# A change to a kernel

A Trainium2 kernel in raw Bass. Each change is traced through the code before it is run; then its result is given, and at the end why.

## The inputs

The reference program's inputs, by name, type and shape:

~~~text
x: float32 [32, 128, 128]
ctx_1024: float32 [32, 77, 128]
mask_Bx1xSxS2_ff1: float32 [32, 1, 128, 77]
L0_attn_Wq: float32 [128, 128]
L0_attn_Wk: float32 [128, 128]
L0_attn_Wv: float32 [128, 128]
L0_attn_Wo: float32 [128, 128]
L0_attn_gn_weight: float32 [128]
L0_attn_gn_bias: float32 [128]
L0_xattn_wq_w: float32 [128, 128]
L0_xattn_wq_b: float32 [128]
L0_xattn_wk_w: float32 [128, 128]
L0_xattn_wk_b: float32 [128]
L0_xattn_wv_w: float32 [128, 128]
L0_xattn_wv_b: float32 [128]
L0_xattn_wo_w: float32 [128, 128]
L0_xattn_wo_b: float32 [128]
L0_ffn_ln1_g: float32 [128]
L0_ffn_ln1_b: float32 [128]
L0_ffn_attn_w: float32 [128, 128]
L0_ffn_ln2_g: float32 [128]
L0_ffn_ln2_b: float32 [128]
L0_ffn_gate_w: float32 [8, 128]
L0_ffn_gate_proj: float32 [8, 512, 128]
L0_ffn_up_proj: float32 [8, 512, 128]
L0_ffn_down_proj: float32 [8, 128, 512]
L1_attn_W_write: float32 [128, 128]
L1_attn_W_read: float32 [128, 128]
L1_attn_decay: float32 []
L1_attn_log_alpha: float32 []
L1_xattn_Wq: float32 [128, 128]
L1_xattn_Wk: float32 [128, 128]
L1_xattn_Wv: float32 [128, 128]
L1_xattn_Wp: float32 [128, 128]
L1_xattn_bp: float32 [128]
L1_xattn_lq1: float32 [4]
L1_xattn_lk1: float32 [4]
L1_xattn_lq2: float32 [4]
L1_xattn_lk2: float32 [4]
L1_xattn_subln_w: float32 [8]
L1_ffn_Wg: float32 [8, 128]
L1_ffn_W1: float32 [8, 256, 128]
L1_ffn_W2: float32 [8, 128, 256]
L1_ffn_W3: float32 [8, 256, 128]
~~~

## The kernel

This version passes the check below. Parts that the changes do not touch are left out, as marked.

~~~python
import math
from collections import namedtuple
from contextlib import ExitStack
import concourse.bass as bass
import numpy as np
from concourse import mybir
F32 = mybir.dt.float32
F16 = mybir.dt.float16
BF16 = mybir.dt.bfloat16
I32 = mybir.dt.int32
ALU = mybir.AluOpType
ACT = mybir.ActivationFunctionType
AX = mybir.AxisListType
P = 128
EPS = 1e-5
def build(nc, D, out):
    NB, S, C = D["x_tok"].shape[1], D["x_T"].shape[2], D["x_T"].shape[0]
    SK = D["ctx_T"].shape[2]
    GB = 4
    NG = NB // GB
# ... lines 21 to 25 left out
    with ExitStack() as ctx:
        def sb(name, shape, dt=F32, scope=ctx):
            return scope.enter_context(nc.sbuf_tensor(name, shape, dt))
        def signal(name):
            return ctx.enter_context(nc.semaphore(name))
        ps = ctx.enter_context(nc.psum_tensor("ps", [P, 8, 512], F32))
# ... lines 32 to 80 left out
        def signals(stage, names):
            return namedtuple(stage, names)(*[signal(f"{stage}_{n}") for n in names.split()])
# ... lines 83 to 94 left out
        L = signals("load", "proj x_T0 x_T1 picks cols mats decay x_tok later moe0 mask moe1")
# ... lines 96 to 98 left out
        N = signals("ln", "stats aggr eps rstd")
        normed = signal("x_normalized")
        LN_AT = {"ret": 0, "x0": NG, "moe": 2 * NG, "fin": 4 * NG, "mem": 5 * NG, "x1": 6 * NG, "choice": 7 * NG}
        NORMED = {"ret": 0, "x0": NG, "fin": 2 * NG, "mem": 3 * NG, "x1": 4 * NG, "choice": 5 * NG}
# ... lines 103 to 155 left out
        R = signals("ret", "full7 free7 scored masked av y_copied ystat yaggr moments step root affine "
# ... lines 157 to 174 left out
        def ret_tensor(e):
            def project(G, which):
                n = 3 * G + which
                bank = 6 + n % 2
                if n >= 2:
                    e.wait_ge(R.free7, n - 1)
# ... lines 181 to 189 left out
                ins.then_inc(R.full7, 1)
            def scores(b):
# ... lines 192 to 195 left out
                e.wait_ge(R.free7, 3 * G + 2)
# ... lines 197 to 200 left out
                ins.then_inc(R.scored, 1)
            def values(b):
                G, i = divmod(b, GB)
                e.wait_ge(R.masked, 2 * b + 2)
                e.wait_ge(R.free7, 3 * G + 3)
# ... lines 206 to 245 left out
        def ret_vector(e):
# ... lines 247 to 252 left out
            for b in range(NB):
                e.wait_ge(R.scored, b + 1)
# ... lines 255 to 263 left out
            y_stats(NG - 1)
            e.wait_ge(R.ystat, NG)
            for b in range(NB):
                ins = e.bn_aggr(ymv[:, b, :], ystat[:, b, :])
            ins.then_inc(R.yaggr, 1)
            e.wait_ge(R.moments, 1)
            chain = Link(e, R.step)
            chain(e.tensor_copy(mean_h, ps[:, 6, 0:NB]))
            chain(e.tensor_tensor(delta, ymv[:, :, 0], mean_h, ALU.subtract))
            chain(e.tensor_tensor(dvar, delta, delta, ALU.mult))
            chain(e.tensor_tensor(dvar, dvar, ymv[:, :, 1], ALU.add))
            e.wait_ge(R.moments, 2)
            chain(e.tensor_scalar(v_h, ps[:, 6, 0:NB], EPS, None, ALU.add))
            e.wait_ge(R.root, 1)
            chain(e.reciprocal(r_tmp, r_tmp))
            e.wait_ge(L.cols, 16)
            chain(e.tensor_scalar(y_scale, r_tmp, col("gn_w"), None, ALU.mult))
            chain(e.tensor_tensor(delta, mean_h, y_scale, ALU.mult))
            chain(e.tensor_scalar(y_bias, delta, -1.0, col("gn_b"), ALU.mult, ALU.add))
            e.wait_ge(L.x_tok, 16)
            for G in range(NG + 1):
                if G < NG:
                    e.wait_ge(R.out, G + 1)
                    add_to_x(e, G, bank4(G % 3)).then_inc(R.added, 1)
                    e.wait_ge(R.added, G + 1)
                    layer_stats(e, LN_AT["ret"] + G, G, x_tile(G))
                if G >= 1:
                    normalize(e, LN_AT["ret"] + G - 1, G - 1, x_tile(G - 1), x_tile(G - 1)).then_inc(normed, 1)
        def ret_scalar(e):
            def project(G, which):
                n = 3 * G + which
                bank = 6 + n % 2
                s = G % 2
                e.wait_ge(R.full7, n + 1)
                if G >= 2:
                    e.wait_ge(R.av, GB * (G - 1))
                if which == 0:
                    for j in range(2):
                        ins = e.activation(qB[:, s, j, :], ps[:, bank, :], ACT.Copy, scale=picks[:, j:j + 1])
                elif which == 1:
                    ins = e.copy(kT[:, s, :], ps[:, bank, :])
                else:
                    for i in range(GB):
                        flat = vB[:, s, i, :, :, :].rearrange("p g j c -> p g (j c)")
                        dst = bass.AP(tensor=flat.tensor, offset=flat.offset,
                                      ap=[list(flat.ap[0]), [64, 4], [48, 2], [1, C // 8]])
                        ins = e.copy(dst, ps[:, bank, i * C:(i + 1) * C].rearrange("p (g j d) -> p g j d", g=4, j=2))
                ins.then_inc(R.free7, 1)
            def affine(G):
                for b in range(G * GB, (G + 1) * GB):
                    ins = e.activation(yT[:, b, :], yT[:, b, :], ACT.Identity, scale=y_scale[:, b:b + 1],
                                       bias=y_bias[:, b:b + 1])
                ins.then_inc(R.affine, 1)
            e.wait_ge(L.picks, 16)
            project(0, 0)
            project(0, 1)
            e.wait_ge(setup, VZERO)
            project(0, 2)
            for b in range(NB + 1):
                G, i = divmod(b, GB)
                if i == 0 and G >= 1:
                    e.wait_ge(R.av, b)
                    e.copy(yT[:, group(G - 1), :], bank4(4 + (G - 1) % 2)).then_inc(R.y_copied, 1)
                if i < 3 and G + 1 < NG:
                    project(G + 1, i)
            e.wait_ge(R.step, 5)
            e.activation(r_tmp, v_h, ACT.Sqrt).then_inc(R.root, 1)
            e.wait_ge(R.step, 9)
            affine(0)
            for G in range(NG + 2):
                if G + 1 < NG:
                    affine(G + 1)
                if G >= 2:
                    g = G - 2
                    e.wait_ge(xT_full, RENEWED["ret"] + g + 1)
                    e.copy(x_T[:, group(g), :], bank4(4 + g % 2)).then_inc(xT_free, 1)
        def ret_gpsimd(e):
            e.wait_ge(setup, HALF)
            for G in range(NG):
                layer_rstd(e, LN_AT["ret"] + G, G)
# ... lines 344 to 350 stand in the diff
        WIN, STEP = 27, 25
        c_qT = sb("x0_qT", [P, 2, GN], scope=x0_scope)
        c_kB = sb("x0_kB", [P, 2, 4, GB, SK], scope=x0_scope)
        c_V = sb("x0_V", [P, 2, 3, GB, C], scope=x0_scope)
        c_rep = sb("x0_ctx", [P, 2, GB, 3, P], scope=x0_scope)
        c_t = sb("x0_t", [P, 2, 8 * SK], scope=x0_scope)
        c_r = sb("x0_r", [P, 3, 8 * SK], scope=x0_scope)
# ... lines 358 to 363 stand in the diff
        c_shift = sb("x0_shift", [P, NB], scope=x0_scope)
        c_mask = sb("x0_mask", [P, NB, SK], scope=x0_scope)
        qbias = sb("x0_qbias", [P, 1], scope=x0_scope)
        kbias = sb("x0_kbias", [P, 4], scope=x0_scope)
        x0_scope.close()
        Q_FACTOR = 1.0 / (NEG * math.sqrt(8.0))
        NU = 2 * NB
        X_LAST = NB + 7
        def jobs7(b):
            G, i = divmod(b, GB)
            jobs = ((("q", G + 1), ("k", G + 1)), (("V0", G + 1), ("V1", G + 1)), (("out", G - 1), ("V2", G + 1)),
                    (("renew", G - 2), None))[i]
            made = ("q", "k", "V0", "V1", "V2")
            return [job if job and (0 < job[1] < NG if job[0] in made else 0 <= job[1] < NG) else None for job in jobs]
        USE7 = {(what, 0): n for n, what in enumerate(("q", "k", "V0", "V1", "V2"))}
        for b_ in range(X_LAST):
# ... lines 380 to 386 stand in the diff
                if n:
                    e.wait_ge(X.free7, n)
                if what == "q":
                    ins = e.matmul(ps[:, 7, :], W("x0_q"), x_T[:, group(G), :], start=True, stop=True)
                elif what == "k":
                    ins = e.matmul(ps[:, 7, 0:GB * SK], W("x0_k"), ctx_T[:, group(G), :], start=True, stop=True)
                elif what in ("V0", "V1", "V2"):
                    if what == "V0":
                        e.wait_ge(x0_in[G % 2], 16 * (G // 2 + 1))
                    for i in range(GB):
                        ins = e.matmul(ps[:, 7, i * C:(i + 1) * C], c_rep[:, G % 2, i, int(what[1]), :], W("x0_v"),
                                       start=True, stop=True)
                elif what == "out":
                    e.wait_ge(X.cT, 2 * G + 2)
                    for i in range(GB):
                        ins = e.matmul(ps[:, 7, i * C:(i + 1) * C], c_cT[:, G % 2, i * S:(i + 1) * S], W("x0_o"),
                                       start=True, stop=True)
                else:
                    e.wait_ge(normed, NORMED["x0"] + G + 1)
                    ins = turn(e, 7, x_tile(G))
                ins.then_inc(X.full7, 1)
            def scores(u):
                b, half = divmod(u, 2)
                G, i = divmod(b, GB)
                if u >= 2:
                    e.wait_ge(X.sc_free, u - 1)
                if half == 0 and i == 0:
                    e.wait_ge(X.free7, USE7["k", G] + 1)
                for g in (2 * half, 2 * half + 1):
                    ins = e.matmul(ps[:, g, 0:4 * SK].rearrange("p (j k) -> p j k", j=4),
                                   c_qT[32 * g:32 * g + 32, G % 2, i * S:(i + 1) * S],
                                   c_kB[32 * g:32 * g + 32, G % 2, :, i, :], start=True, stop=True)
                ins.then_inc(X.scored, 1)
            def turn_shifted(u):
                e.wait_ge(X.soft, u + 1)
                if u:
                    e.wait_ge(X.exped, u)
                for n in range(2):
                    for T in range(3):
                        ins = e.transpose(ps[:, 4 + n, T * S:(T + 1) * S],
                                          c_d[:, u % 2, T, 4 * n:4 * n + 4, :].rearrange("p j k -> p (j k)"), ident)
                ins.then_inc(X.turned, 1)
            def values(b):
                G, i = divmod(b, GB)
                e.wait_ge(X.exped, 2 * b + 2)
# ... lines 432 to 438 stand in the diff
                        for g in range(4):
                            ch = slice(32 * g, 32 * g + 32)
                            ins = e.matmul(ps[ch, 6, at:at + S],
                                           xmask[:, 4 if T else 3, ch] if summing else c_V[:, G % 2, T, i, ch],
                                           c_pT[:, b % 2, g, T, :], start=T == 0, stop=T == 2)
                ins.then_inc(X.val_full, 1)
            e.wait_ge(L.later, LATER)
            job7("q", 0)
            job7("k", 0)
            keep_busy(e, 3, 16)
            scores(0)
            scores(1)
            for what in ("V0", "V1", "V2"):
                job7(what, 0)
            for b in range(X_LAST):
                first, second = jobs7(b)
                if 0 <= 2 * b - 1 < NU:
                    turn_shifted(2 * b - 1)
                if first:
                    job7(*first)
                if b + 1 < NB:
                    scores(2 * b + 2)
                    scores(2 * b + 3)
                if 0 <= b - 1 < NB:
                    values(b - 1)
                if b < NB:
# ... lines 465 to 470 stand in the diff
                e.wait_ge(X.scored, u + 1)
                e.tensor_tensor(c_t[:, u % 2, :].rearrange("p (g j k) -> p g j k", g=2, j=4),
                                ps[:, 2 * half:2 * half + 2, 0:4 * SK].rearrange("p g (j k) -> p g j k", j=4),
                                c_mask[:, b:b + 1, :].unsqueeze(1).broadcast_to([P, 2, 4, SK]),
                                ALU.mult).then_inc(X.sc_free, 1)
            def negative(u):
                e.wait_ge(X.sc_free, u + 1)
                if u >= 3:
                    e.wait_ge(X.soft, u - 2)
                e.scalar_tensor_tensor(c_r[:, u % 3, :], c_t[:, u % 2, :], 0.0, c_t[:, u % 2, :], ALU.is_equal,
                                       ALU.subtract).then_inc(X.negated, 1)
            def lowest(u):
                e.wait_ge(X.negated, u + 1)
                if u >= 2:
# ... lines 485 to 501 stand in the diff
                e.wait_ge(X.full7, n)
                add_to_x(e, G, bank4(7)).then_inc(X.free7, 1)
                e.wait_ge(X.free7, n)
                layer_stats(e, LN_AT["x0"] + G, G, x_tile(G))
            e.tensor_scalar(qbias[:, :], col("xq_b"), Q_FACTOR, None, ALU.mult).then_inc(X.init, 1)
            e.tensor_scalar(kbias[:, :], picks[:, 2:6], col("xk_b"), None, ALU.mult).then_inc(X.init, 1)
            e.wait_ge(L.mask, 16)
            for b in range(X_LAST):
                G, i = divmod(b, GB)
                m = b // 2 - 1
                paired = b % 2 == 1 and 0 <= m < NB // 2
                if b == GB:
                    e.wait_ge(L.mask, 32)
                if b < NB:
                    masked(2 * b)
                if 0 <= 2 * b - 1 < NU:
                    lowest(2 * b - 1)
                if paired:
# ... lines 520 to 527 stand in the diff
                    negative(2 * b + 1)
                if i == 2 and 0 <= G - 1 < NG:
                    add_up(G - 1)
        def x0_scalar(e):
            def job7(what, G):
                if what == "out":
                    return
                s = G % 2
                e.wait_ge(X.full7, USE7[what, G] + 1)
                if what == "q":
                    if G == 0:
                        e.wait_ge(X.init, 2)
                    if G >= 2:
                        e.wait_ge(X.scored, 2 * GB * (G - 1))
                    ins = e.activation(c_qT[:, s, :], ps[:, 7, :], ACT.Identity, scale=Q_FACTOR, bias=qbias[:, 0:1])
                elif what == "k":
                    if G >= 2:
                        e.wait_ge(X.scored, 2 * GB * (G - 1))
                    for j in range(4):
                        ins = e.activation(c_kB[:, s, j, :, :], ps[:, 7, 0:GB * SK].rearrange("p (b k) -> p b k", b=GB),
                                           ACT.Identity, scale=picks[:, 2 + j:3 + j], bias=kbias[:, j:j + 1])
                elif what in ("V0", "V1", "V2"):
                    if G == 0:
                        e.wait_ge(X.zeroed, 2)
                    if G >= 2:
                        e.wait_ge(X.val_full, GB * (G - 1))
                    for j in range(4):
                        rows_j = slice(32 * j, 32 * j + 32)
                        src = ps[rows_j, 7, :].rearrange("p (b g j d) -> p b g j d", b=GB, g=4, j=4)
                        dst = c_V[rows_j, s, int(what[1]), :, :].rearrange("p b (g j d) -> p b g j d", g=4, j=4)
                        ins = e.copy(dst[:, :, :, j, :], src[:, :, :, j, :])
                else:
                    ins = e.copy(x_T[:, group(G), :], bank4(7))
                ins.then_inc(X.free7, 1)
            def exponentials(u):
                b, half = divmod(u, 2)
                e.wait_ge(X.turned, u + 1)
                if b >= 2:
# ... lines 566 to 571 stand in the diff
                if G >= 2:
                    e.wait_ge(X.full7, USE7["out", G - 2] + 1)
                q0 = 2 * S * (m % 2)
                e.activation(c_cT[:, G % 2, q0:q0 + 2 * S], c_raw[:, m % 2, :, :].rearrange("p b q -> p (b q)"),
                             ACT.Identity, bias=col("xv_b")).then_inc(X.cT, 1)
            def normalized(G):
                e.wait_ge(X.shift, 2 * G + 2)
                for i in range(GB):
                    b = G * GB + i
                    ins = e.activation(x_tok[:, b, :], x_tok[:, b, :], ACT.Identity, scale=rstd[:, b:b + 1],
                                       bias=c_shift[:, b:b + 1])
                ins.then_inc(normed, 1)
            for what in ("q", "k", "V0", "V1", "V2"):
                job7(what, 0)
            for b in range(X_LAST):
                G, i = divmod(b, GB)
                first, second = jobs7(b)
# ... lines 589 to 599 stand in the diff
                    job7(*second)
        def x0_gpsimd(e):
            def windows(u):
                flat = c_r[:, u % 3, :]
                return bass.AP(tensor=flat.tensor, offset=flat.offset,
                               ap=[list(flat.ap[0]), [STEP, 3], [SK, 8], [1, WIN]])
            def shifted(u):
                e.wait_ge(X.peak, u + 1)
                if u >= 2:
                    e.wait_ge(X.turned, u - 1)
# ... lines 610 to 615 stand in the diff
                e.tensor_scalar(c_shift[:, group(G)], mv[:, group(G), 0], -1.0, None, ALU.mult).then_inc(X.shift, 1)
                e.wait_ge(N.rstd, at + 1)
                e.wait_ge(X.shift, 2 * G + 1)
                e.tensor_tensor(c_shift[:, group(G)], c_shift[:, group(G)], rstd[:, group(G)],
                                ALU.mult).then_inc(X.shift, 1)
            e.memset(c_d[:, :, :, :, :], 0.0).then_inc(X.zeroed, 1)
            e.memset(c_V[:, :, :, :, :], 0.0).then_inc(X.zeroed, 1)
            e.wait_ge(L.later, LATER)
            e.wait_ge(X.zeroed, 1)
            for b in range(X_LAST):
                G, i = divmod(b, GB)
                if 0 <= 2 * b - 1 < NU:
                    shifted(2 * b - 1)
                if i == 1 and G < NG:
                    e.tensor_tensor(x_tok[:, group(G), :], x_tok[:, group(G), :],
# ... lines 631 to 636 stand in the diff
            e.dma_start(c_mask[:, 0:GB, :], D["mask"][:, 0:GB, :]).then_inc(L.mask, 16)
            for G in range(2):
                e.dma_start(c_rep[:, G, :, :, :], D["ctx_win"][:, group(G), :, :]).then_inc(x0_in[G], 16)
            e.wait_ge(L.mask, 16)
            e.dma_start(c_mask[:, GB:, :], D["mask"][:, GB:, :]).then_inc(L.mask, 16)
            for G in range(NG - 2):
                e.wait_ge(X.full7, USE7["V2", G] + 1)
                e.dma_start(c_rep[:, G % 2, :, :, :], D["ctx_win"][:, group(G + 2), :, :]).then_inc(x0_in[G % 2], 16)
        def x0_left(e):
            e.wait_ge(X.free7, len(USE7))
        A_NAMES = ("nat_full nat_free split tr_full exped val_full sums_in val_free full2 free2 full3 free3 mT_full mT_free "
                   "keys z squares rms cN biased init lam rows_out sums_out")
        A, AB = second_life("x1", A_NAMES, R, R_END)
        a1_early = ExitStack()
        a_kT = sb("x1_kT", [P, GB, SK], scope=a1_early)
        a_kB = sb("x1_kB", [P, 2, GB, 8 * SK], scope=a1_early)
        a_V = sb("x1_V", [P, 2, 4, GB, C], scope=a1_early)
        a_part = sb("x1_parts", [P, 2, 4, 32], BF16, scope=a1_early)
        a_less = sb("x1_less", [P, 8 * SK], BF16, scope=a1_early)
        ctx_r = sb("x1_ctx", [P, 2, GB, 360], scope=a1_early)
        ident16 = sb("x1_ident16", [P, P], BF16, scope=a1_early)
        lw = sb("x1_lw", [P, 12], scope=a1_early)
        neg_lam = sb("x1_neg_lam", [P, 1], scope=a1_early)
        sub_w = sb("x1_sub_w", [P, 1], scope=a1_early)
        a1_scope = ExitStack()
        a_qT = sb("x1_qT", [P, 2, GN], scope=a1_scope)
        a_peak = sb("x1_peak", [P, 2, 4, 8], scope=a1_scope)
        a_rest = sb("x1_rest", [P, 2, 4, 8], scope=a1_scope)
        a_mT = sb("x1_mT", [P, 2, S], BF16, scope=a1_scope)
        a_pT = sb("x1_pT", [P, 2, 4, 5, S], scope=a1_scope)
        a_L = sb("x1_L", [P, 2, 2, S], scope=a1_scope)
        a_t = sb("x1_t", [P, 2, 2, S], scope=a1_scope)
        a_z = sb("x1_z", [P, 2, GN], scope=a1_scope)
        a_LL = sb("x1_LL", [P, 2, GN], scope=a1_scope)
        a_sq = sb("x1_sq", [P, GN], scope=a1_scope)
        a_e2 = sb("x1_e2", [P, GN], scope=a1_scope)
        a_rr = sb("x1_rr", [P, GN], scope=a1_scope)
        a_cN = sb("x1_cN", [P, GN], scope=a1_scope)
        a1_scope.close()
        ctx_in = [signal("ctx_even_landed"), signal("ctx_odd_landed")]
        LAM_INIT = 0.8 - 0.6 * math.exp(-0.3 * 4)
        T_ROWS = (P, P, P, P, 104)
        A_LAST = NB + 8
        def keys_of(table, g, T):
            return table[32 * g:32 * g + 32, P * T:P * T + T_ROWS[T]]
        def heads_of(table, att):
            first = table[:, 256 * att:256 * att + 256].rearrange("p (t j k) -> p j t k", t=2, j=4)
            return first, table[:, 512 + 52 * att:564 + 52 * att].rearrange("p (j k) -> p j k", j=4)
        QUERY_BANKS = (0, 1, 7)
        def misc_of(w):
            G, i = divmod(w, GB)
            jobs = ((("q", G + 1), ("V4", G)), (("V0", G + 1), ("out", G - 2)),
                    (("rms", G - 1), ("V1", G + 1)), (("renew", G - 2), ("k", G + 2)))[i]
            made = ("q", "k", "V0", "V1", "V4")
            return [(what, g) if (0 < g < NG if what in made else 0 <= g < NG) else None for what, g in jobs]
        def count_misc():
            uses = {2: {("V0", 0): 0, ("V4", 0): 1, ("q", 0): 2}, 3: {("k", 0): 0, ("V1", 0): 1}}
            before = {}
            for w in range(-1, A_LAST):
                before[w] = len(uses[2]), len(uses[3])
                for bank, job in zip((2, 3), misc_of(w)):
                    if job:
                        uses[bank][job] = len(uses[bank])
            return uses[2], uses[3], before
        USE2, USE3, MISC_BEFORE = count_misc()
        def bank_of(what, g):
            return 2 if (what, g) in USE2 else 3
        def filled(what, g):
            return A.full2 if (what, g) in USE2 else A.full3
        def emptied(what, g):
            return A.free2 if (what, g) in USE2 else A.free3
        def fills(what, g):
            return AB.full2 + USE2[what, g] if (what, g) in USE2 else AB.full3 + USE3[what, g]
        def empties(what, g):
            return AB.free2 + USE2[what, g] if (what, g) in USE2 else AB.free3 + USE3[what, g]
        def x1_tensor(e, early=None):
            def misc(w, what, g):
                bank = bank_of(what, g)
                e.wait_ge(emptied(what, g), empties(what, g))
                if 0 <= w < NB:
                    e.wait_ge(A.exped, AB.exped + 4 * w + 3)
# ... lines 718 to 756 left out
            def by_key(b, s, at, less):
# ... lines 758 to 763 left out
                if at == 0 and not less:
                    if n >= 2:
                        e.wait_ge(A.exped, AB.exped + n - 1)
# ... lines 767 to 802 left out
            def values(b, att, summing):
                G, i = divmod(b, GB)
                if att == 0 and summing == 0:
                    e.wait_ge(A.exped, AB.exped + 4 * b + 4)
                    for what in ("V0", "V1", "V4"):
                        e.wait_ge(emptied(what, G), empties(what, G) + 1)
                    if b:
                        e.wait_ge(A.val_free, AB.val_free + b)
# ... lines 811 to 819 left out
                if att == 1 and summing == 1:
                    ins.then_inc(A.val_full, 1)
            def turn_peaks(b):
                if b:
                    e.wait_ge(A.exped, AB.exped + 4 * b)
# ... lines 825 to 857 left out
        def x1_vector(e, early=None):
# ... lines 859 to 867 left out
            def values_of(what, G):
                src = bank4(bank_of(what, G))
                e.wait_ge(filled(what, G), fills(what, G) + 1)
                if G >= 2:
                    e.wait_ge(A.val_full, AB.val_full + GB * (G - 1))
# ... lines 873 to 880 left out
            def products(b):
                e.wait_ge(A.sums_in, AB.sums_in + b + 1)
# ... lines 883 to 885 left out
                e.scalar_tensor_tensor(a_t[:, b % 2, 1, :], ps[:, 6, 2 * S:3 * S], neg_lam[:, 0:1], a_L[:, b % 2, 0, :],
                                       ALU.mult, ALU.mult).then_inc(A.val_free, 1)
# ... lines 888 to 897 left out
            def add_up(G):
                e.wait_ge(A.biased, AB.biased + G + 1)
# ... lines 900 to 939 left out
        def x1_scalar(e, early=False):
            def misc(what, G):
# ... lines 942 to 949 left out
                elif what == "k":
                    if G:
                        e.wait_ge(A.keys, AB.keys + G)
                    e.copy(a_kT[:, :, :], src[:, 0:GB * SK].rearrange("p (b k) -> p b k", b=GB)).then_inc(
                        emptied(what, G), 1)
                else:
                    e.copy(x_T[:, group(G), :], bank4(bank_of(what, G))).then_inc(emptied(what, G), 1)
# ... lines 957 to 962 left out
            def exponentials(b, s):
# ... lines 964 to 966 left out
                if b >= 2:
                    e.wait_ge(A.val_full, AB.val_full + b - 1)
# ... lines 969 to 975 left out
                ins.then_inc(A.exped, 1)
# ... lines 977 to 983 left out
            def sums(b):
                e.wait_ge(A.val_full, AB.val_full + b + 1)
                if b >= 2:
                    e.wait_ge(A.val_free, AB.val_free + b - 1)
                    e.wait_ge(A.z, AB.z + 2 * (b - 1))
                e.copy(a_L[:, b % 2, :, :], ps[:, 6, :].rearrange("p (a t q) -> p a t q", a=2, t=2)[:, :, 1, :]).then_inc(
                    A.sums_in, 1)
            def peaks_in(b):
# ... lines 992 to 994 left out
                e.copy(a_mT[:, b % 2, :], ps[:, 4, 0:S]).then_inc(A.mT_free, 1)
# ... lines 996 to 1001 left out
            for w in range(-1, A_LAST):
# ... lines 1003 to 1015 left out
                if 0 <= w - 1 < NB:
                    sums(w - 1)
                if i == 1 and 0 <= G - 1 < NG:
                    squares(G - 1)
        def x1_gpsimd(e, early=None):
# ... lines 1021 to 1048 left out
            def combine(b):
                G, i = divmod(b, GB)
                q = slice(i * S, (i + 1) * S)
                e.wait_ge(A.val_free, AB.val_free + b + 1)
# ... lines 1053 to 1073 left out
            for w in range(-1, A_LAST):
# ... lines 1075 to 1079 left out
                if i == 0 and 0 <= G - 1 < NG:
                    e.tensor_tensor(x_tok[:, group(G - 1), :], x_tok[:, group(G - 1), :],
                                    rows[:, 1:2, :].broadcast_to([P, GB, C]), ALU.add).then_inc(A.biased, 1)
# ... lines 1083 to 1103 left out
        Y, YB = second_life("mem", "chain act mask wc_full wc v_full v s_full s out added", X, X_END)
# ... lines 1105 to 1160 left out
        def memory_scalar(e):
# ... lines 1162 to 1168 left out
            for G in range(NG + 3):
                if G < NG:
# ... lines 1171 to 1174 left out
                    e.copy(vC[:, s, :, :], bank4(s)).then_inc(Y.v, 1)
                if G >= 3:
                    g = G - 3
                    e.wait_ge(xT_full, RENEWED["mem"] + g + 1)
                    e.copy(x_T[:, group(g), :], bank4(6 + g % 2)).then_inc(xT_free, 1)
        def memory_vector(e):
# ... lines 1181 to 1183 left out
            chain(e.reciprocal(m_sm[:, 2:3], m_sm[:, 1:2]))
# ... lines 1185 to 1215 left out
        M = signals("moe", "n1 t1 nT prod xh n2 t2 tT lg pool_set chain counts_in ex exp_i hot_lo hot_hi0 "
# ... lines 1217 to 1355 left out
        def route_vector(e):
# ... lines 1357 to 1417 left out
            chain(e.reciprocal(weight[:, 0, :], weight[:, 0, :]))
# ... lines 1419 to 1525 left out
        def tiles_scalar(e):
# ... lines 1527 to 1532 left out
            def weights_in(j):
# ... lines 1534 to 1536 left out
                e.copy(tile_w[:, j % 2, 0, :], gate_f[:, bass.ds(at, I0)])
                e.copy(tile_w[:, j % 2, 1, :], up_f[:, bass.ds(at, I0)]).then_inc(M.wide, 1)
# ... lines 1539 to 1614 left out
        def mix_scalar(e):
# ... lines 1616 to 1629 left out
            def renew(G):
                e.wait_ge(xT_full, RENEWED["fin"] + G + 1)
                e.copy(x_T[:, group(G), :], bank4(G % 2)).then_inc(xT_free, 1)
# ... lines 1633 to 1650 left out
        Z = signals("choice", "chain answered edge pool exp counted count_in half steps hot_hi hot_lo hot_tok "
# ... lines 1652 to 1749 left out
        def select_vector(e):
# ... lines 1751 to 1837 left out
            e.reciprocal(rsum[:, :], ps[:, 4, 8:8 + NE1]).then_inc(Z.rsum, 1)
# ... lines 1839 to 1894 left out
        def experts_scalar(e):
            for x in range(NE1):
                e.wait_ge(Z.xg_turned, x + 1)
                e.copy(c_xgT[:, x, :], ps[:, 4, :]).then_inc(Z.xT, 1)
# ... lines 1899 to 2096 left out
    B, S, C = i["x"].shape
# ... lines 2098 to 2141 left out
~~~

## The check

Each version is built for the chip and then run in the instruction-level simulator with its race detector on. The run must end, and the outputs must be finite and agree with the reference within bounds. A version can fail by a data race, a semaphore race, a deadlock, NaN or inf, wrong values, a read of memory that it has not written, or a refusal by the build. The simulator fills memory that was never written with NaN and refuses most reads of bytes that still belong to an earlier tile. The race detector takes semaphore waits and drains, with what follows from them, as order. Queue order serves between TensorE's matmuls and transposes, except in the row-tile case below; on another engine it does not order a compute instruction's write after an earlier compute instruction's read, whatever the distance. It also counts as data races, when nothing orders them, two engines on one PSUM bank and 32-partition quadrant, reads included; two matmuls from different row tiles of one tiling mode into one bank and quadrant; and two Pool instructions in which different Q7 cores both read or both write the same 16 partitions, the cores being counted from each operand's start partition. A wait on an engine's compute instruction covers its earlier compute instructions. Most reads of SBUF or PSUM bytes last written under another tensor's name are refused, padding included.

## Change 1, to the kernel above

~~~diff
--- before.py
+++ after.py
@@ -344,7 +344,7 @@
         def ret_left(e):
             e.wait_ge(xT_free, RENEWED["ret"] + NG)
         a_scope.close()
-        X = signals("x0", "full7 free7 scored sc_free negated peak soft turned exped val_full val_free raw cT biased "
+        X = signals("x0", "full7 free7 scored sc_free negated peak soft turned exped val_full val_free raw num_in cT biased "
                     "init zeroed shift")
         x0_scope = ExitStack()
         x0_in = [signal("x0_even_landed"), signal("x0_odd_landed")]
@@ -358,6 +358,7 @@
         c_m = sb("x0_m", [P, 2, 8], scope=x0_scope)
         c_d = sb("x0_d", [P, 2, 3, 8, 32], scope=x0_scope)
         c_pT = sb("x0_pT", [P, 2, 4, 3, S], scope=x0_scope)
+        c_num = sb("x0_num", [P, 2, 2, S], scope=x0_scope)
         c_over = sb("x0_over", [P, 2, S], scope=x0_scope)
         c_raw = sb("x0_raw", [P, 2, 2, S], scope=x0_scope)
         c_cT = sb("x0_cT", [P, 2, GN], scope=x0_scope)
@@ -380,7 +381,7 @@
             for job_ in jobs7(b_):
                 if job_:
                     USE7[job_] = len(USE7)
-        X_END = (len(USE7), len(USE7), *[NU] * 7, NB, NB // 2, NB // 2, NB // 2, NG, 2, 2, 2 * NG)
+        X_END = (len(USE7), len(USE7), *[NU] * 7, NB, NB // 2, NB // 2, NB // 2, NB // 2, NG, 2, 2, 2 * NG)
         def x0_tensor(e):
             def job7(what, G):
                 n = USE7[what, G]
@@ -432,7 +433,8 @@
                 if i == 0:
                     e.wait_ge(X.free7, USE7["V2", G] + 1)
                 if b >= 2 and b % 2 == 0:
-                    e.wait_ge(X.val_free, b // 2)
+                    e.wait_ge(X.raw, b // 2)
+                    e.wait_ge(X.num_in, b // 2)
                 for summing in range(2):
                     at = (2 * (b % 2) + summing) * S
                     for T in range(3):
@@ -465,6 +467,8 @@
                     turn_shifted(2 * b)
                 if second:
                     job7(*second)
+        def pair_of_sums(m):
+            return ps[:, 6, :].rearrange("p (b t q) -> p b t q", b=2, t=2)
         def x0_vector(e):
             def masked(u):
                 b, half = divmod(u, 2)
@@ -485,17 +489,11 @@
                     e.wait_ge(X.soft, u - 1)
                 e.tensor_reduce(c_m[:, u % 2, :], c_r[:, u % 3, :].rearrange("p (h k) -> p h k", h=8), AX.X,
                                 ALU.min).then_inc(X.peak, 1)
-            def pair_of_sums(m):
-                return ps[:, 6, :].rearrange("p (b t q) -> p b t q", b=2, t=2)
             def inverse_sums(m):
                 e.wait_ge(X.val_full, 2 * m + 2)
+                if m:
+                    e.wait_ge(X.val_free, m)
                 e.reciprocal(c_over[:, :, :], pair_of_sums(m)[:, :, 1, :]).then_inc(X.raw, 1)
-            def contexts(m):
-                e.wait_ge(X.raw, m + 1)
-                if m >= 2:
-                    e.wait_ge(X.cT, m - 1)
-                e.tensor_tensor(c_raw[:, m % 2, :, :], pair_of_sums(m)[:, :, 0, :], c_over[:, :, :],
-                                ALU.mult).then_inc(X.val_free, 1)
             def add_up(G):
                 n = USE7["out", G] + 1
                 e.wait_ge(X.biased, G + 1)
@@ -520,8 +518,6 @@
                     inverse_sums(m)
                 if b < NB:
                     negative(2 * b)
-                if paired:
-                    contexts(m)
                 if b < NB:
                     masked(2 * b + 1)
                     lowest(2 * b)
@@ -566,6 +562,11 @@
                     e.wait_ge(X.val_full, b - 1)
                 e.activation(c_pT[:, b % 2, 2 * half:2 * half + 2, :, :].rearrange("p g t q -> p g (t q)"),
                              ps[:, 4:6, 0:3 * S], ACT.Exp, scale=-NEG).then_inc(X.exped, 1)
+            def numerators(m):
+                e.wait_ge(X.val_full, 2 * m + 2)
+                if m >= 2:
+                    e.wait_ge(X.val_free, m - 1)
+                e.copy(c_num[:, m % 2, :, :], pair_of_sums(m)[:, :, 0, :]).then_inc(X.num_in, 1)
             def contexts(m):
                 G = m // 2
                 e.wait_ge(X.val_free, m + 1)
@@ -589,11 +590,13 @@
                 if 0 <= 2 * b - 1 < NU:
                     exponentials(2 * b - 1)
                 if b % 2 == 1 and 0 <= b // 2 - 1 < NB // 2:
-                    contexts(b // 2 - 1)
+                    numerators(b // 2 - 1)
                 if first:
                     job7(*first)
                 if b < NB:
                     exponentials(2 * b)
+                if b % 2 == 1 and 0 <= b // 2 - 1 < NB // 2:
+                    contexts(b // 2 - 1)
                 if i == 3 and 0 <= G - 1 < NG:
                     normalized(G - 1)
                 if second:
@@ -610,6 +613,13 @@
                 e.tensor_tensor(c_d[:, u % 2, :, :, 0:WIN], windows(u),
                                 c_m[:, u % 2, :].unsqueeze(1).unsqueeze(3).broadcast_to([P, 3, 8, WIN]),
                                 ALU.subtract).then_inc(X.soft, 1)
+            def contexts(m):
+                e.wait_ge(X.raw, m + 1)
+                e.wait_ge(X.num_in, m + 1)
+                if m >= 2:
+                    e.wait_ge(X.cT, m - 1)
+                e.tensor_tensor(c_raw[:, m % 2, :, :], c_num[:, m % 2, :, :], c_over[:, :, :],
+                                ALU.mult).then_inc(X.val_free, 1)
             def norm_shift(G):
                 at = LN_AT["x0"] + G
                 layer_rstd(e, at, G)
@@ -631,6 +641,8 @@
                                     rows[:, 0:1, :].broadcast_to([P, GB, C]), ALU.add).then_inc(X.biased, 1)
                 if b < NB:
                     shifted(2 * b)
+                if b % 2 == 1 and 0 <= b // 2 - 1 < NB // 2:
+                    contexts(b // 2 - 1)
                 if i == 2 and 0 <= G - 1 < NG:
                     norm_shift(G - 1)
         def x0_sync(e):
~~~

### Trace

1. Hunks in order.
   - Names: `num_in` is inserted in X after `raw`.
   - Buffer: `c_num` [P, 2, 2, S] is added in the x0 scope, before `c_over`.
   - `X_END` gains one more `NB // 2`.
   - Tensor `values(b)`: the wait on `X.val_free` becomes waits on `X.raw` and `X.num_in`, guarding bank 6.
   - `pair_of_sums` moves to the build's scope.
   - Vector: `inverse_sums` gains a wait on `X.val_free` >= m; `contexts` and its call are gone.
   - Scalar: `numerators(m)` is new, copying from bank 6 to `c_num`; its `contexts` moves after `exponentials(2 * b)`.
   - Pool: `contexts(m)` multiplies `c_num` by `c_over` into `c_raw` and increments `val_free`.

2. Do the names and end values still match? The names are full7, free7, seven from scored to exped, val_full, val_free, raw, num_in, cT, biased, init, zeroed, shift. The tuple gives two lengths, seven NU, NB, four NB//2, NG, 2, 2, 2*NG. The four cover val_free, raw, num_in and cT, each incremented once per m. The eleven names of `second_life("mem", ...)` match the first eleven of X if mapped by position, and val_free is still the eleventh. `second_life` itself is left out.

3. Does the changed incrementer of val_free upset that second life? The last val_free increment comes from Pool. Scalar `contexts` waits for it and increments cT; the "out" job waits `X.cT` >= 2*G+2; vector's add_up waits full7; and `x0_left` waits for every free7. The increment is ordered before any engine leaves the stage.

4. Space and legality. `STEP` 25 and `WIN` 27 over three windows suggest SK = 77, and S is 128 by the transposes. `c_num` takes 2*2*128*4 = 2048 bytes per partition. The total depends on left-out tensors, but the x1 tensors opened after `x0_scope.close()` list about 97 KB, against about 86 KB for x0 with the new one if NB is 16. The growth is small. The Pool multiply reads `c_num` and `c_over` and writes `c_raw`, all in SBUF, so the rule that GpSimd cannot touch PSUM is kept. The scalar copy from PSUM to SBUF is legal. Whether one further semaphore fits depends on left-out lines; nothing printed counts them.

5. SBUF handshakes. Writers before first read: `c_num[:, 0]` is written by `numerators(0)` and `c_over` by `inverse_sums(0)`; Pool waits num_in >= 1 and raw >= 1. Reuse of the single `c_over`: `inverse_sums(1)` waits val_free >= 1, so Pool's contexts(0) has finished reading. Reuse of `c_num` slot 0 at m = 2: the wait is val_free >= 1, which is contexts(0), its last reader. `c_raw` slot 0 at m = 2: Pool waits cT >= 1, which is scalar's contexts(0). All three hold at later m, since each wait grows by one with m.

6. Does the new order deadlock? Take m = 0, b = 3. Tensor issued values(1) in trip 2, so val_full reaches 2. Vector in trip 3 does masked(6), lowest(5), inverse_sums(0). Scalar does exponentials(5), then numerators(0), exponentials(6), contexts(0). Pool does shifted(5), shifted(6), contexts(0). shifted(6) needs peak 7, from lowest(6), which follows inverse_sums(0) on vector; inverse_sums(0) needs only val_full 2. Tensor's values(2) needs raw 1 and num_in 1, neither of which waits on values(2). exponentials(6) needs turned 7, after values(2) on tensor; numerators(0) is earlier on scalar. No cycle appears. At m = 1, b = 5, inverse_sums(1) needs val_free 1, from Pool in trip 3. In the last pair, m = NB/2-1 and b = NB+1, still below X_LAST = NB+7; Pool then has no shifted(2b) ahead. The stage drains.

7. Is bank 6 safe against tensor? Before its first write of a pair, values(2) waits raw >= 1 (the vector read) and num_in >= 1 (the scalar read). Both readers of pair 0 are finished. For odd b the other half of the pair is written after the even one on tensor's queue, and no reader starts before val_full 2m+2. That side holds.

8. Are the two readers kept apart? Vector issues `e.reciprocal(c_over[:, :, :], pair_of_sums(m)[:, :, 1, :])` after `e.wait_ge(X.val_full, 2 * m + 2)` and, for m > 0, `e.wait_ge(X.val_free, m)`. Scalar issues `e.copy(c_num[:, m % 2, :, :], pair_of_sums(m)[:, :, 0, :])` after the same val_full wait and, for m >= 2, val_free >= m-1. Both access patterns lie in `ps[:, 6, :]` on all 128 partitions. The columns are disjoint, but the check counts two engines on one bank and quadrant, reads included, and the Trainium skill's PSUM page says a ScalarE read together with a VectorE read raises PSUM_COLLISION even on disjoint columns.

9. Could an indirect chain order them? Before numerators(0), scalar ran exponentials(5), which waits turned 6, hence soft 6, hence peak 6, from vector's lowest(5). Vector issues lowest(5) just before inverse_sums(0), so the chain stops one instruction short of the reciprocal. Its signal `raw` is awaited by tensor values(2) and Pool contexts(0), neither of which precedes scalar's numerators(0). In the other direction, inverse_sums(0) waits nothing that num_in feeds. For m = 1, val_free 1 covers numerators(0), not numerators(1). For m=NB/2-1 the exponentials and lowest are absent in that trip. No wait on raw by scalar or on num_in by vector exists. Removing vector's `contexts` left vector's reciprocal as its only reader of the bank, while the other read went to another engine.

10. Other new neighbours. Scalar's contexts(m), moved later, writes `c_cT` for an "out" job that comes in trip 4G+6; for G = 0, contexts(1) runs in trip 5. Pool's contexts and the neighbouring shifted use different buffers, each spanning all partitions from partition 0, so each Q7 core keeps to its own 16.

11. Weighing: the handshakes for SBUF and for tensor's rewrite of bank 6 hold, and no deadlock is seen. The unordered reads of bank 6 by ScalarE and VectorE at m = 0 exist in every schedule and recur for each pair. The forecast is a data race through a PSUM bank conflict, first between `inverse_sums(0)` and `numerators(0)`.

Verdict before the run: it fails with a data race (chance of passing: 4 in 100).

### Result

The version failed with a data race.

~~~text
PsumBankConflict: PSUM bank conflict (core 0): Activation READ(ps) and the earlier DVE READ(ps) both use PSUM bank 6, partitions 0-31, and nothing orders them: the earlier instruction is DVE instruction #263 and engine Activation is only synchronized with DVE instructions through #262.
Prior Instruction I-12707 : DVE Reciprocal wait:S[x0_val_full]>=2 out=[dt.float32@x0_over_set:[[256, 128], [1, 256]]] in=[dt.float32@ps_set+3200:[[4096, 128], [256, 2], [1, 128]]]  update:S[x0_raw]++1
Current Instruction I-16555 : ACT TensorCopy wait:S[x0_val_full]>=2 out=[dt.float32@x0_num_set:[[512, 128], [1, 256]]] in=[dt.float32@ps_set+3072:[[4096, 128], [256, 2], [1, 128]]]  update:S[x0_num_in]++1
~~~

## Trying a fix

Steps 8 and 9 found this: DVE instruction #263 is `inverse_sums(0)`, and I-16555 is scalar `numerators(0)`, synchronized only through #262. Both wait for `x0_val_full` >= 2 and read bank 6. Scalar must wait for `raw` >= m + 1.

~~~diff
--- before.py
+++ after.py
@@ -564,4 +564,5 @@
                              ps[:, 4:6, 0:3 * S], ACT.Exp, scale=-NEG).then_inc(X.exped, 1)
             def numerators(m):
+                e.wait_ge(X.raw, m + 1)
                 e.wait_ge(X.val_full, 2 * m + 2)
                 if m >= 2:
~~~

Each numerator copy now follows its pair's reciprocal. The next reciprocal already waits for `val_free`, which Pool raises after `num_in`, so readers alternate in both directions. The new wait could form a cycle, but `inverse_sums(m)` needs only `val_full` and the previous pair's `val_free`, both produced before scalar reaches `numerators(m)`. Increments of `raw` stay ordered after the waits. No count or buffer changes; the remaining risk is a second fault involving left-out lines. Chance of passing: 90 in 100.

The patched version passed the check.

The run confirms that the check accepts the order reciprocal, copy, next reciprocal. It was not run on a chip. The patch cures the fault and keeps the change. It gives up overlap of a pair's two reads; tensor's wait on `X.raw` becomes redundant, since `num_in` now implies it. The forecast's "both produced before scalar reaches `numerators(m)`" fails at m = NB/2-1: no exponentials precede it in that trip, so `val_full` may come later, without a cycle.

## Why change 1 failed

The deciding rule, in the check and on the Trainium skill's PSUM page, is that two engines on one bank and quadrant need an order, reads included. In the passing kernel's x0 stage Vector made both reads of the bank, so no second engine read it there.

A chip is exposed too: the page measured ScalarE-read against VectorE-read raising PSUM_COLLISION, mostly with wrong data, when they overlap. Whether these two overlap in time was not run.

The trace in hindsight. Step 4 is false in "about 86 KB for x0": with S = C = 128, SK = 77 and, as that step supposes, NB = 16, the printed x0 tensors with `c_num` add up to 83,572 bytes, about 84 KB; its 97 KB for x1 holds (96,984). Nothing in the forecast rests on it. Step 2 on `second_life` and step 4 on the SBUF total and semaphore count rested on left-out lines. The result settles that the build accepted the failing version; the patched version has the same tensors and the same number of semaphores. Step 6's finding of no deadlock was not run past the conflict in the failing version; the patched version, with one wait more, ran to the end.

To carry over. When one of two reads of a PSUM bank moves to another engine and both touch the same quadrant, check that a wait, or a chain of waits through other engines, orders one read after the other. Here the chain through Pool's `val_free` orders the copy before the next pair's reciprocal, and the patch's wait on `raw` orders it after its own pair's. A shared wait on the producer and disjoint columns do not order them.
